# A change to a kernel

A Trainium2 kernel in raw Bass. Each change is traced through the code before it is run; then its result is given, and at the end why.

## The inputs

From the reference program:

~~~python
kernel_name = 'mk_xattn_seq_d4_seqx_r4_85a322'
~~~

The reference program's inputs, by name, type and shape:

~~~text
x: float32 [8, 112, 320]
ctx_2048: float32 [8, 375, 512]
fside_Bx4x4_0: float32 [8, 4, 4]
fside_S_0: float32 [112]
L0_xattn_to_q_w: float32 [320, 320]
L0_xattn_to_k_w: float32 [512, 320]
L0_xattn_to_v_w: float32 [512, 320]
L0_xattn_to_k_object_w: float32 [512, 320]
L0_xattn_to_v_object_w: float32 [512, 320]
L0_xattn_to_k_others_w: float32 [512, 320]
L0_xattn_to_v_others_w: float32 [512, 320]
L0_xattn_to_k_ip_w: float32 [512, 320]
L0_xattn_to_v_ip_w: float32 [512, 320]
L0_xattn_to_out_w: float32 [320, 320]
L0_xattn_to_out_b: float32 [320]
L1_xattn_w_q: float32 [320, 320]
L1_xattn_w_k: float32 [512, 320]
L1_xattn_w_v: float32 [512, 320]
L1_xattn_w_k_ip: float32 [512, 320]
L1_xattn_w_v_ip: float32 [512, 320]
L1_xattn_w_out: float32 [320, 320]
L1_xattn_b_out: float32 [320]
L2_xattn_Wq: float32 [320, 320]
L2_xattn_Wk: float32 [320, 512]
L2_xattn_Wv: float32 [320, 512]
L2_xattn_Wk_ip: float32 [320, 512]
L2_xattn_Wv_ip: float32 [320, 512]
L2_xattn_Wo: float32 [320, 320]
L2_xattn_bo: float32 [320]
L3_xattn_W_q: float32 [320, 320]
L3_xattn_W_k: float32 [512, 320]
L3_xattn_W_v: float32 [512, 320]
L3_xattn_W_k_ip: float32 [512, 320]
L3_xattn_W_v_ip: float32 [512, 320]
L3_xattn_W_out: float32 [320, 320]
L3_xattn_b_out: float32 [320]
~~~

## The kernel

This version passes the check below. Parts that the changes do not touch are left out, as marked.

~~~python
from contextlib import ExitStack
import concourse.bass as bass
from concourse import mybir
F32 = mybir.dt.float32
BF16 = mybir.dt.bfloat16
ACT = mybir.ActivationFunctionType
ALU = mybir.AluOpType
AX = mybir.AxisListType
B, SQ, C, T, CC = 8, 112, 320, 375, 512
H, D = 20, 16
SCALE = D ** -0.5
NEG = -10000.0
EPS = 1e-12
SEM_SCALE = 0.5
TXT = 77
MAIN = [367, 367, 375, 371]
SEGS = [[(0, TXT), (TXT, 367)], [(0, 367)], [(0, TXT), (TXT, 375)], [(0, 371)]]
SMALL = [[0, 1], [2, 3], [], [4]]
QUAD = [0, 1, 2, 3, 3]
NCK = CC // 128
NT = 3
COLS = [(0, 0), (128, 0), (192, 64)]
LAYERS = 4
UNITS = LAYERS * B
GROUPS = 5
CHUNKS = GROUPS * NT
VW = 22
ONE_COL, R_COL, N_COL = 16, 17, 21
KPARTS = [0, 0, 0, 1, 1, 2]
QPARTS = [0, 1, 2, 0, 1, 0]
# ... lines 31 to 36 stand in the diff
    [("K", 0), ("K", 1), ("K", 2), ("VT", 0), ("V", 0), ("V", 1), ("V", 2)],
    [("K", 0), ("K", 1), ("K", 2), ("V", 0), ("V", 1), ("V", 2), ("G", 0), ("G", 1), ("G", 2)],
# ... lines 39 to 41 left out
def layer(u):
    return u // B
def batch(u):
    return u % B
def rows_of(l, c):
    return min(128, MAIN[l] - 128 * c)
def small_groups(u):
    return len(SMALL[layer(u)])
def piece_base(u):
    return sum(len(PIECES[layer(v)]) for v in range(u))
def v_base(u):
    return sum(1 for v in range(u) for kind, _ in PIECES[layer(v)] if kind in ("V", "VT"))
def small_nth(u):
    return sum(1 for v in range(u + 1) if small_groups(v))
def small_dmas(u):
    return sum(small_groups(v) for v in range(u + 1))
def parts_of(u, p):
    kind, _ = PIECES[layer(u)][p]
    return 3 if kind == "K" and len(SEGS[layer(u)]) == 2 else 2
def weight(kind, u, n):
    l = layer(min(u, UNITS - 1))
    ns = len(SEGS[l])
    if kind == "kv":
        what, i = PIECES[l][n[0]]
        if what == "K":
            t0, t1 = SEGS[l][-1]
# ... lines 68 to 78 stand in the diff
    if 1 <= s <= UNITS:
        u = s - 1
        first, span = 0.16, 0.76
        for k in range(CHUNKS):
            steps.append((first + span * k / CHUNKS, "b", u, k))
# ... lines 84 to 105 left out
def tensor_order():
    order, now = [], 0.0
    for s in range(-1, UNITS + 2):
# ... lines 109 to 115 left out
        at = 0.0
        while due or fill:
            if due and (not fill or due[0][0] * length <= at):
                if not fill:
                    at = max(at, due[0][0] * length)
                step = due.pop(0)[1:]
            else:
                step = fill.pop(0)
# ... lines 124 to 127 left out
TENSOR = tensor_order()
def followers(rules, extra=()):
    steps = list(extra)
    for at, kind, u, n in TENSOR:
        for after, lag, called in rules:
# ... lines 133 to 136 left out
    return sorted(steps, key=lambda step: step[0])
def start_of(s):
    first = ("s", s, 0) if s < UNITS else ("b", s - 1, 0)
    return max(next(at for at, *step in TENSOR if tuple(step) == first) - 4.0, 0.0)
# ... lines 141 to 162 stand in the diff
        if kind == "g" or kind == "kv" and n[1] == 0:
            use = (kind, u, n if kind == "g" else n[0])
# ... lines 165 to 167 left out
                unfinished = last
        if kind == "kv" and n[1] == parts_of(u, n[0]) - 1:
# ... lines 170 to 176 stand in the diff
    with ExitStack() as ctx:
        def sb(name, shape, dt=F32):
            return ctx.enter_context(nc.sbuf_tensor(name, shape, dt))
        def sem(name):
            return ctx.enter_context(nc.semaphore(name))
        WA = {n: sb("wa_" + n, [128, NCK, C]) for n in ("k", "v", "kip", "vip")}
        WB = {n: sb("wb_" + n, [128, NCK, C]) for n in ("k", "v")}
        W = [WA, WB, WA, WB]
        WQ2 = sb("wq", [128, 2, NT, C])
        WO2 = sb("wo", [128, 2, NT, C])
        WQ = [WQ2[:, l % 2, :, :] for l in range(LAYERS)]
        WO = [WO2[:, l % 2, :, :] for l in range(LAYERS)]
        BIAS = sb("bias", [128, LAYERS, NT])
        BIAS3 = sb("bias_third", [128, LAYERS, NT])
        CT = [sb(f"ctx{p}", [128, NCK, T]) for p in range(2)]
# ... lines 192 to 201 stand in the diff
        VT = [sb(f"v_text{k}", [128, H, VW]) for k in range(3)]
        KC01 = sb("k_parts01", [128, 3, 2, T], BF16)
        KC = [KC01[:, :, 0, :], KC01[:, :, 1, :], sb("k_parts2", [128, 3, T], BF16)]
        KR = [sb(f"k_rest{t}", [128, T]) for t in range(NT)]
        QC = sb("q_parts", [128, 3, NT * SQ], BF16)
        QR = sb("q_rest", [128, NT * SQ])
        PT = [sb(f"probs{k}", [128, NT, 4 * SQ]) for k in range(2)]
        ZT = [sb(f"gp{k}", [128, 4 * SQ]) for k in range(2)]
# ... lines 210 to 216 stand in the diff
        SM = sb("small_scores", [SQ, 2, H, 4])
        SM3 = [sb(f"small_scores3{p}", [SQ, 1, H, 4]) for p in range(3)]
# ... lines 219 to 225 left out
        QS = sb("sem", [SQ, H, 4])
        PST = [sb(f"small_probs_t{p}", [80, 2, SQ]) for p in range(2)]
        VR = sb("small_v_rep", [80, 2, C])
        VB = sb("small_v_blk", [80, 2, C])
        ZR = sb("z_rec", [SQ, 2, H])
        OS = sb("o_sum", [SQ, C])
# ... lines 232 to 244 stand in the diff
        ANY = sb("any_inside", [SQ, B])
        IDN = sb("ident", [128, 128])
        HM = sb("head_mask", [80, C])
        GXY = sb("grid", [SQ, 2])
        IPM = sb("image_rows", [128, 2])
        SPM = sb("spatial", [SQ, 1])
        ONES = sb("ones", [128, 128])
        NSEL = sb("norm_select", [128, VW])
        SEG = sb("segments", [4, T], BF16)
        def bank(name):
            return ctx.enter_context(nc.psum_tensor(name, [128, 512], F32))
        SB_ = [bank("scores0"), bank("scores1")]
        ST = [bank("scores_t0"), bank("scores_t1")]
        KVB = [bank("kv0"), bank("kv1")]
        OT = bank("o_acc")
        MI = bank("misc")
        ALL_BANKS = SB_ + ST + KVB + [OT, MI]
# ... lines 262 to 275 stand in the diff
        q_ready, q1_ready, q_rest = sem("q_ready"), sem("q1_ready"), sem("q_rest")
        q2_ready, q3_ready = sem("q2_ready"), sem("q3_ready")
        k_packed = [sem("k_packed01"), sem("k_packed2")]
        q_packed = [sem("q_packed01"), sem("q_packed2")]
        s_ready, s_used = sem("s_ready"), sem("s_used")
        m_ready, m1_ready, m2_ready, m_packed = sem("m_ready"), sem("m1_ready"), sem("m2_ready"), sem("m_packed")
        st_ready, exp_done, pv_done, ot_used = sem("st_ready"), sem("exp_done"), sem("pv_done"), sem("ot_used")
        gp_ready, z_ready, z_used = sem("gp_ready"), sem("z_ready"), sem("z_used")
        sx_ready, se_ready, ps_ready = sem("sx_ready"), sem("se_ready"), sem("ps_ready")
        pst_ready, pst_copied, vr_in, vb_ready = sem("pst_ready"), sem("pst_copied"), sem("vr_in"), sem("vb_ready")
        sq_ready, sq_done = sem("sq_ready"), sem("sq_done")
        o2_ready, h_used, o_ready = sem("o2_ready"), sem("h_used"), sem("o_ready")
        otf_ready, otf_copied, y_ready, x_ready = sem("otf_ready"), sem("otf_copied"), sem("y_ready"), sem("x_ready")
        stored = sem("stored")
        dve_step = sem("dve_step")
        block = ctx.enter_context(nc.Block())
        @block.sync
        def _(sp):
            def load_w(name, dst, s):
                sp.dma_start(dst[:, :, :], ins[name].rearrange("(k p) c -> p k c", p=128)).then_inc(s, 16)
# ... lines 296 to 338 stand in the diff
                    if i == 1:
                        sp.dma_start(rows[:, 0:16, :], KC01[:, part, :, :]).then_inc(k_packed[0], 16)
                    else:
                        sp.dma_start(rows[:, 16:H, :], KC[2][64:128, part, :]).then_inc(k_packed[1], 16)
            def pack_q(u, part):
                if u > 2:
                    sp.wait_ge(st_ready, CHUNKS * (u - 2))
                sp.wait_ge([q1_ready, q2_ready, q3_ready][part], u + 1)
                for r in range(len(QPARTS)):
                    if QPARTS[r] == part:
                        rows = QP[u % 3][D * r:D * r + D, :, :]
                        sp.dma_start(rows[:, 0:16, :], QC[:, part, 0:2 * SQ]).then_inc(q_packed[0], 16)
                        sp.dma_start(rows[:, 16:H, :], QC[64:128, part, 2 * SQ:]).then_inc(q_packed[1], 16)
            def pack_m(u, part):
                sp.wait_ge([m1_ready, m2_ready][part], u + 1)
                for s in range(2):
                    row, first = PROWS + 2 * s + part, H * min(s, len(SEGS[layer(u)]) - 1)
                    sp.dma_start(QP[u % 3][row:row + 1, :, :], MP[first:first + H, part, :]).then_inc(m_packed, 16)
            for _, kind, u, n in SYNC:
                if kind == "k":
                    pack_k(u, n)
                elif kind in ("q1", "q2", "q3"):
# ... lines 361 to 404 stand in the diff
                kind, u, n = BEFORE[use]
                if kind == "g":
                    pe.wait_ge(z_ready, CHUNKS * (u - L3) + n + 1)
                    return
                what, i = PIECES[layer(u)][n]
# ... lines 410 to 416 left out
            def misc_free(use):
                if MISC_BEFORE[use] is None:
                    return
                kind, u = MISC_BEFORE[use]
                if kind == "Q":
                    pe.wait_ge(q_rest, u + 1)
                elif kind == "M":
                    pe.wait_ge(m2_ready, u + 1)
                elif kind == "t":
                    pe.wait_ge(pst_copied, small_nth(u))
                elif kind == "T":
# ... lines 428 to 433 stand in the diff
                dst = KVB[BANK["kv", u, p]]
# ... lines 435 to 442 stand in the diff
                if kind == "K":
                    c0 = COLS[i][0]
                    t0, t1 = SEGS[l][-1]
                    if part < 2:
                        w = W[l]["kip" if two else "k"]
                        for k in chunks:
# ... lines 449 to 454 stand in the diff
                elif kind == "VT":
                    for k in chunks:
                        last = mm(dst[0:TXT, 0:C], ct[:, k, 0:TXT], W[l]["v"][:, k, :],
                                  start=(k == 0), stop=(k == NCK - 1))
# ... lines 459 to 464 left out
                else:
                    r = rows_of(3, i)
                    for k in chunks:
                        last = mm(dst[0:r, 0:T - 128 * i], ct[:, k, 128 * i:128 * i + r], ct[:, k, 128 * i:T],
                                  start=(k == 0), stop=(k == NCK - 1))
                if part == parts_of(u, p) - 1:
                    last.then_inc(kv_ready, 1)
            def queries(u):
# ... lines 473 to 478 stand in the diff
                    pe.wait_ge(x_ready, u - B + 1)
                misc_free(("Q", u))
                for t, (c0, _) in enumerate(COLS):
# ... lines 482 to 484 left out
                last.then_inc(q_ready, 1)
# ... lines 486 to 497 left out
            def maxima(u):
                pe.wait_ge(s_used, (u + 1) * H)
                misc_free(("M", u))
                nc.tensor.transpose(MI[0:4 * H, 0:SQ], MX[:, :], IDN[0:SQ, 0:SQ]).then_inc(m_ready, 1)
            def small_t(u):
                pe.wait_ge(ps_ready, small_nth(u))
                misc_free(("t", u))
                for k in range(small_groups(u)):
                    last = nc.tensor.transpose(MI[0:80, k * 128:k * 128 + SQ],
                                               SP_[:, k, :, :].rearrange("p h n -> p (h n)"), IDN[0:SQ, 0:SQ])
                last.then_inc(pst_ready, 1)
# ... lines 509 to 516 stand in the diff
                n = u * CHUNKS + k
                r = rows_of(layer(u), c)
# ... lines 519 to 526 left out
            def back_values(u, g):
                l = layer(u)
                gn = u * GROUPS + g
                ns = len(SEGS[l])
                if g == 0:
                    pe.wait_ge(v_ready, v_base(u + 1))
                    pe.wait_ge(ones_ready, u + 1)
                    if l == 3:
# ... lines 535 to 540 stand in the diff
                    pe.wait_ge(exp_done, gn * NT + c + 1)
                    r = rows_of(l, c)
                    if c == 0 and ns == 2:
# ... lines 544 to 546 left out
                    for j in range(4):
                        last = mm(OT[32 * j:32 * j + VW, o0:o0 + SQ], VA[u % 3][0:r, c, 4 * g + j, :],
                                  pt[0:r, c, j * SQ:(j + 1) * SQ], start=(c == 0), stop=(c == 2 and l < 3),
                                  tile_position=(0, 32 * j))
# ... lines 551 to 605 left out
            for _, kind, u, n in TENSOR:
# ... lines 607 to 625 left out
                    final_heads(u)
                elif kind == "T":
# ... lines 628 to 633 stand in the diff
                return nc.scalar.activation(dst, src, ACT.Copy, scale=scale)
            def load_ctx(u):
                if u > 1:
                    act.wait_ge(kv_ready, piece_base(u - 1))
                act.dma_start(CT[u % 2][:, :, :], ins["ctx0" if layer(u) == 0 else "ctx1"][batch(u)]
                              .rearrange("(k p) t -> p k t", p=128)).then_inc(ctx_in[u % 2], 16)
            def load_x(b, s):
# ... lines 641 to 660 stand in the diff
                act.wait_ge(kv_ready, piece_base(u) + p + 1)
                if u:
                    act.wait_ge(k_packed[i // 2], 96 * u)
                copy(KC[i][:, 0, 0:m], KVB[BANK["kv", u, p]][:, 0:m]).then_inc(k1_ready, 1)
            def k_second(u, p):
# ... lines 666 to 668 left out
                copy(KC[i][:, 1, 0:m], KR[i][:, 0:m]).then_inc(k2_ready, 1)
            def v_copy(u, p):
                l = layer(u)
                kind, i = PIECES[l][p]
# ... lines 673 to 678 stand in the diff
                         src[0:TXT, 0:C].rearrange("p (h c) -> p h c", h=H)).then_inc(v_ready, 1)
                    return
                r = rows_of(l, i)
                copy(VA[u % 3][0:r, i, :, 0:D], src[0:r, 0:C].rearrange("p (h c) -> p h c", h=H),
                     scale=IPM[0:r, 1:2] if i == 0 and len(SEGS[l]) == 2 else 1.0).then_inc(v_ready, 1)
            def query_first(u):
                act.wait_ge(q_ready, u + 1)
# ... lines 686 to 701 left out
            def maxima(u):
                ns = len(SEGS[layer(u)])
# ... lines 704 to 712 left out
            def small_t(u):
                k = small_groups(u)
                act.wait_ge(pst_ready, small_nth(u))
                if u > 1:
                    act.wait_ge(otf_ready, u - 1)
                copy(PST[u % 2][:, 0:k, :], MI[0:80, 0:128 * k]
                     .rearrange("p (k q) -> p k q", k=k)[:, :, 0:SQ]).then_inc(pst_copied, 1)
# ... lines 720 to 729 stand in the diff
            def store(u):
                b = batch(u)
# ... lines 732 to 734 left out
                act.dma_start(out_t[b, 256:C, :], XT[64:128, 2, b, :]).then_inc(stored, 16)
            for _, kind, u, n in SCALAR:
# ... lines 737 to 759 left out
                elif kind == "T":
                    act.wait_ge(otf_ready, u + 1)
                    copy(OTF[:, :, :].rearrange("p t q -> p (t q)"), MI[:, 0:NT * SQ]).then_inc(otf_copied, 1)
                elif kind == "L":
                    load_ctx(u)
                elif kind == "l":
# ... lines 766 to 830 stand in the diff
                dve.wait_ge(k1_ready, 3 * u + i + 1)
                if u:
                    dve.wait_ge(k3_ready, 3 * (u - 1) + i + 1)
                v.tensor_tensor(KR[i][:, 0:m], KVB[BANK["kv", u, p]][:, 0:m], KC[i][:, 0, 0:m],
                                ALU.subtract).then_inc(k_rest, 1)
            def gram(u, p):
                i = PIECES[3][p][1]
                r, wd = rows_of(3, i), MAIN[3] - 128 * i
                src = KVB[BANK["kv", u, p]]
# ... lines 840 to 857 left out
            def max_of(u, h):
# ... lines 859 to 863 left out
                src = SB_[n % 2]
# ... lines 865 to 990 left out
            for _, kind, u, n in VECTOR:
# ... lines 992 to 1015 left out
                elif kind == "h2" and layer(u) == 3:
                    semantic(u)
                elif kind == "h3" and layer(u) == 3:
# ... lines 1019 to 1036 stand in the diff
                    last = g_.tensor_copy(KC[i][:, :, m + 4 * k:m + 4 * k + 4], KSM[:, :, grp, i, b, :])
                last.then_inc(k3_ready, 1)
            def ones(u):
# ... lines 1040 to 1043 left out
                g_.tensor_tensor(VA[u % 3][:, 0, :, ONE_COL:ONE_COL + 1], marks, marks, ALU.mult).then_inc(ones_ready, 1)
            def mask_small_v(u):
                if small_groups(u):
                    pool.wait_ge(vr_in, 16 * small_dmas(u))
                    if small_nth(u) > 1:
                        pool.wait_ge(otf_ready, max(w for w in range(u) if small_groups(w)) + 1)
# ... lines 1050 to 1052 left out
            for _, kind, u, n in POOL:
                if kind == "k":
                    k_third(u, n)
                elif kind == "one":
# ... lines 1057 to 1064 stand in the diff
    from concourse.bass_utils import run_bass_kernel_spmd
    def arr(name):
# ... lines 1067 to 1069 left out
    small = list(range(TXT, TXT + 8)) + list(range(T - 8, T))
# ... lines 1071 to 1098 left out
    biases = np.zeros((4, NT * 128), np.float32)
# ... lines 1100 to 1112 left out
    arrays, ins = {}, {}
# ... lines 1114 to 1116 left out
        ins[name] = nc.dram_tensor("in_" + name, a.shape, mybir.dt.from_np(a.dtype), kind="ExternalInput").ap()
# ... lines 1118 to 1121 left out
~~~

## The check

Each version is built for the chip and then run in the instruction-level simulator with its race detector on. The run must end, and the outputs must be finite and agree with the reference within bounds. A version can fail by a data race, a semaphore race, a deadlock, NaN or inf, wrong values, a read of memory that it has not written, or a refusal by the build. The simulator fills memory that was never written with NaN and refuses most reads of bytes that still belong to an earlier tile.

## Change 1, to the kernel above

~~~diff
--- before.py
+++ after.py
@@ -31,6 +31,7 @@
 PROWS = 16 * len(KPARTS)
 XROWS = PROWS + 4
 L3 = 3 * B
+SETUPS = [([0, 1], -1), ([2, 3], 2), ([4], 4)]
 PIECES = [
     [("K", 0), ("K", 1), ("K", 2), ("VT", 0), ("V", 0), ("V", 1), ("V", 2)],
     [("K", 0), ("K", 1), ("K", 2), ("V", 0), ("V", 1), ("V", 2)],
@@ -68,11 +69,17 @@
             return 0.8 if n[1] == 2 else (t1 - t0) / 300
         return (T - 128 * i) / 300 if what == "G" else 1.07
     return {"s": 0.17, "b": 0.22, "pv": 1.0 + 0.3 * (ns - 1), "g": 0.76 * (n % NT + 1), "n": 0.45, "M": 0.15,
-            "t": 0.3, "H": 0.6 * ns, "T": 0.7 + 0.5 * small_groups(min(u, UNITS - 1)), "R": 2.0, "Q": 2.0}[kind]
+            "t": 0.3, "H": 0.6 * ns, "T": 0.7 + 0.5 * small_groups(min(u, UNITS - 1)), "R": 2.0, "Q": 2.0,
+            "X": 2.5, "Xt": 0.4, "N": 0.3}[kind]
 def timed_steps(s):
     steps = []
     if s + 1 < UNITS:
-        steps.append((0.0 if s < 0 else 0.36, "Q", s + 1, 0))
+        steps.append((0.62 if s < 0 else 0.36, "Q", s + 1, 0))
+    for i, (_, slot) in enumerate(SETUPS):
+        if s == slot:
+            steps += [(0.66, "X", i, 0), (0.76, "Xt", i, 0)]
+    if s == 6:
+        steps.append((0.70, "N", 0, 0))
     if 0 <= s < UNITS:
         steps += [(0.13 + 0.80 * h / H, "s", s, h) for h in range(H)]
         steps.append((0.955, "M", s, 0))
@@ -141,22 +148,27 @@
 SCALAR = followers(
     [("K", 0.3, "c"), ("K", 1.6, "k"), ("V", 0.3, "v"), ("VT", 0.3, "vt"), ("Q", 0.3, "q1"), ("Q", 1.5, "q2"),
      ("b", 0.2, "e"), ("M", 0.3, "M"), ("M", 2.6, "m"), ("t", 0.3, "t"), ("T", 0.3, "T"), ("R", 1.2, "S"),
-     ("H", 2.6, "sq"), ("H", 6.0, "m3")],
+     ("H", 2.6, "sq"), ("H", 6.0, "m3"), ("X", 0.3, "X"), ("N", 1.0, "N")],
     [(start_of(u - 2) + 0.5, "L", u, 0) for u in range(2, UNITS)]
     + [(start_of(u + 1) + 8.0, "l", u, 0) for u in range(UNITS)])
 VECTOR = followers(
     [("K", 1.0, "k"), ("G", 0.2, "G"), ("Q", 0.9, "q1"), ("Q", 2.0, "q2"), ("s", 0.2, "s"), ("M", 0.8, "M"),
-     ("M", 1.5, "m"), ("M", 3.6, "e"), ("H", 0.3, "H"), ("H", 4.6, "h2"), ("H", 7.4, "h3"), ("R", 0.3, "R")]
-    + [("g", 0.2, "z"), ("pv", 0.2, "o"), ("n", 0.2, "o3")])
+     ("M", 1.5, "m"), ("M", 3.6, "e"), ("H", 0.3, "H"), ("H", 4.6, "h2"), ("H", 7.4, "h3"), ("R", 0.3, "R"),
+     ("Xt", 0.3, "Xt"), ("N", 0.3, "N"), ("g", 0.2, "z"), ("pv", 0.2, "o"), ("n", 0.2, "o3")],
+    [(0.0, "segments", 0, 0), (start_of(1) + 20.0, "mask", 0, 0)])
 POOL = followers(
     [("K", 2.3, "k")],
     [(start_of(u - 1) + 0.2, "one", u, 0) for u in range(1, UNITS)] + [(0.0, "one", 0, 0)]
     + [(start_of(u + 1) + 14.0, "w", u, 0) for u in range(UNITS)])
 SYNC = followers(
     [("K", 3.6, "k"), ("Q", 1.0, "q1"), ("Q", 2.1, "q2"), ("Q", 2.7, "q3"), ("M", 0.9, "M1"), ("M", 1.4, "M2")],
-    [(start_of(7) + 1.0, "W", 2, 0), (start_of(15) + 1.0, "W", 3, 0)]
+    [(start_of(0) + 1.0, "WS", 1, 0), (start_of(3) + 1.0, "WS", 2, 0), (start_of(5) + 1.0, "W", 1, 0)]
+    + [(start_of(7) + 1.0, "W", 2, 0), (start_of(15) + 1.0, "W", 3, 0)]
+    + [(0.0, "WO", 0, 0), (start_of(1) + 20.0, "WQ", 1, 0), (start_of(1) + 22.0, "WO", 1, 0)]
     + [(start_of(8 * l - 8) + 2.0, "WQ", l, 0) for l in (2, 3)]
-    + [(start_of(8 * l - 6) + 20.0, "WO", l, 0) for l in (2, 3)])
+    + [(start_of(8 * l - 6) + 20.0, "WO", l, 0) for l in (2, 3)]
+    + [(0.0, "rows", 0, 0), (start_of(0) + 0.8, "rows", 2, 0)]
+    + [(next(at for at, kind, u, _ in TENSOR if (kind, u) == ("X", i)) + 1.2, "small", i, 0) for i in range(3)])
 def banks():
     bank, before, held, last, unfinished = {}, {}, {}, 1, None
     for _, kind, u, n in TENSOR:
@@ -170,7 +182,7 @@
             unfinished = None
     return bank, before
 BANK, BEFORE = banks()
-MISC_USES = [(kind, u) for _, kind, u, _ in TENSOR if kind in ("Q", "M", "t", "T", "R")]
+MISC_USES = [(kind, u) for _, kind, u, _ in TENSOR if kind in ("Q", "M", "t", "T", "R", "X", "N")]
 MISC_BEFORE = {use: MISC_USES[i - 1] if i else None for i, use in enumerate(MISC_USES)}
 def build(nc, ins, out_t):
     dram_vs = nc.dram_tensor("small_v", (5, B, 4, C), F32, kind="Internal").ap()
@@ -192,10 +204,10 @@
         XT = sb("xt", [128, NT, B, SQ])
         KP_ALL = sb("k_packed", [128, 3 * H * T], BF16)
         KP = [KP_ALL[:, k * H * T:(k + 1) * H * T].rearrange("p (h t) -> p h t", h=H) for k in range(3)]
-        WS_NAMES = ["S0_k", "S0_v", "S1_k", "S1_v", "S2_k", "S2_v", "S4_k", "S4_v"]
-        KP32 = KP_ALL[:, :].bitcast(F32)
-        WS = {n: KP32[:, i * NCK * C:(i + 1) * NCK * C].rearrange("p (k c) -> p k c", k=NCK)
-              for i, n in enumerate(WS_NAMES)}
+        KP32 = KP_ALL[:, 2 * H * T:3 * H * T].bitcast(F32)
+        SPARE = [KP32[:, i * NCK * C:(i + 1) * NCK * C].rearrange("p (k c) -> p k c", k=NCK) for i in range(2)]
+        WS = {"S0_k": WB["k"], "S1_k": WB["v"], "S0_v": SPARE[0], "S1_v": SPARE[1],
+              "S2_k": WB["k"], "S2_v": WB["v"], "S4_k": WB["k"], "S4_v": WB["v"]}
         WS["S3_k"], WS["S3_v"] = WS["S2_k"], WS["S2_v"]
         QP = [sb(f"q_packed{p}", [128, H, SQ], BF16) for p in range(3)]
         VA = [sb(f"v{k}", [128, NT, H, VW]) for k in range(3)]
@@ -210,7 +222,6 @@
         GM_ALL = sb("gram", [128, 2304])
         GM = [[GM_ALL[:, k * GRAM_W + GRAM[j]:k * GRAM_W + GRAM[j] + MAIN[3] - 128 * j] for j in range(NT)]
               for k in range(3)]
-        SETUP = GM_ALL
         OTS = sb("o_heads", [128, GROUPS, 2, SQ])
         MX = sb("neg_max", [SQ, 4 * H])
         MP = sb("max_parts", [2 * H, 2, SQ], BF16)
@@ -232,13 +243,12 @@
         O2 = sb("o_second", [SQ, C])
         OTF = sb("o_t", [128, NT, SQ])
         KSM = sb("small_k_parts", [128, 3, 5, NT, B, 4], BF16)
-        KSR = SETUP[:, 1600:1600 + 5 * NT * B * 4]
-        CS = PT[0][:, :, :].rearrange("p c q -> p (c q)")[:, 0:NCK * 4 * B * 4] \
-            .rearrange("p (k g n) -> p k g n", k=NCK, g=4)
-        SQI = SETUP[:, 2080:2080 + NCK * B * 4].rearrange("p (k n) -> p k n", k=NCK)
+        CS = GM_ALL[:, 0:NCK * 4 * B * 4].rearrange("p (k g n) -> p k g n", k=NCK, g=4)
+        XS = GM_ALL[:, 512:512 + C]
+        KSR = GM_ALL[:, 832:832 + NT * 64].rearrange("p (t g n) -> p t g n", t=NT, g=2)
+        SQI = GM_ALL[:, 1024:1024 + NCK * B * 4].rearrange("p (k n) -> p k n", k=NCK)
+        SEG32 = GM_ALL[0:4, 1152:1152 + T]
         IPI = sb("ip_inv_norm", [SQ, B, 4])
-        VSB = SETUP[:, 0:2 * C].rearrange("p (k c) -> p k c", k=2)
-        SEG32 = SETUP[0:4, 2 * C:2 * C + T]
         BB = sb("boxes", [SQ, B, 4, 4])
         IN = sb("inside", [SQ, 4, B, 4])
         MSK = sb("ip_mask", [SQ, B, 2, 4])
@@ -262,14 +272,14 @@
         w_in = [sem(f"w_in{l}") for l in range(LAYERS)]
         wq_in = [sem(f"wq_in{l}") for l in range(LAYERS)]
         wo_in = [sem(f"wo_in{l}") for l in range(LAYERS)]
-        small_in, const_in, rows_in = sem("small_in"), sem("const_in"), sem("rows_in")
+        tokens_in, const_in, segments_in = sem("tokens_in"), sem("const_in"), sem("segments_in")
+        small_in, rows_in, rows2_in = [sem(f"small_in{i}") for i in range(3)], sem("rows_in"), sem("rows2_in")
         x_first, x_rest = sem("x_first"), sem("x_rest")
         ctx_in = [sem(f"ctx_in{p}") for p in range(2)]
-        zeroed, pads_zeroed, seg_ready = sem("zeroed"), sem("pads_zeroed"), sem("seg_ready")
-        ks_ready, ks_copy = sem("ks_ready"), sem("ks_copy")
-        vs_ready, vs_copied, vs_stored = sem("vs_ready"), sem("vs_copied"), sem("vs_stored")
-        ip_sq, ip_summed, ip_sqrt, ip_ready = sem("ip_sq"), sem("ip_summed"), sem("ip_sqrt"), sem("ip_ready")
-        setup_step = sem("setup_step")
+        zeroed, pads_zeroed, v_pads, seg_ready = sem("zeroed"), sem("pads_zeroed"), sem("v_pads"), sem("seg_ready")
+        xs_ready, xs_copied, xt_ready = sem("xs_ready"), sem("xs_copied"), sem("xt_ready")
+        ks_rest, ks_ready, vs_stored = sem("ks_rest"), sem("ks_ready"), sem("vs_stored")
+        ip_sq, ip_ready, ip_summed, ip_sqrt = sem("ip_sq"), sem("ip_ready"), sem("ip_summed"), sem("ip_sqrt")
         kv_ready = sem("kv_ready")
         k1_ready, k_rest, k2_ready, k3_ready = sem("k1_ready"), sem("k_rest"), sem("k2_ready"), sem("k3_ready")
         v_ready, ones_ready, g_ready = sem("v_ready"), sem("ones_ready"), sem("g_ready")
@@ -296,43 +306,44 @@
             def load_third(name, dst, s):
                 sp.dma_start(dst[:, 0:2, :], ins[name][0:256, :].rearrange("(k p) c -> p k c", p=128)).then_inc(s, 16)
                 sp.dma_start(dst[64:128, 2, :], ins[name][256:C, :]).then_inc(s, 16)
+            load_w("L0_kip", WA["kip"], w_in[0])
+            sp.dma_start(SEG32, ins["segments"]).then_inc(segments_in, 16)
+            load_w("L0_k", WA["k"], w_in[0])
             sp.dma_start(CS[:, :, :, :],
-                         ins["ctx_small"].rearrange("(k p) g n -> p k g n", p=128)).then_inc(small_in, 16)
-            for n in WS_NAMES:
-                load_w(n, WS[n], small_in)
+                         ins["ctx_small"].rearrange("(k p) g n -> p k g n", p=128)).then_inc(tokens_in, 16)
+            for n in ("S0_k", "S1_k"):
+                load_w(n, WS[n], small_in[0])
+            load_w("L0_v", WA["v"], w_in[0])
+            sp.wait_ge(pads_zeroed, 1)
+            load_third("L0_q", WQ[0], wq_in[0])
+            for n in ("S0_v", "S1_v"):
+                load_w(n, WS[n], small_in[0])
+            load_w("L0_vip", WA["vip"], w_in[0])
             sp.dma_start(IDN[:, :], ins["ident"]).then_inc(const_in, 16)
+            sp.dma_start(IPM[:, :], ins["image_rows"]).then_inc(const_in, 16)
+            sp.dma_start(BIAS[:, :, :], ins["biases"]).then_inc(const_in, 16)
+            sp.dma_start(BIAS3[64:128, :, :], ins["biases"][0:64, :, :]).then_inc(const_in, 16)
             sp.dma_start(HM[:, :], ins["head_mask"]).then_inc(const_in, 16)
             sp.dma_start(GXY[:, :], ins["grid"]).then_inc(const_in, 16)
-            sp.dma_start(IPM[:, :], ins["image_rows"]).then_inc(const_in, 16)
             sp.dma_start(SPM[:, :], ins["spatial"]).then_inc(const_in, 16)
             sp.dma_start(BB[:, :, :, :], ins["boxes"].rearrange("(o b) m c -> o b m c", o=1)
                          .to_broadcast([SQ, B, 4, 4])).then_inc(const_in, 16)
-            sp.dma_start(BIAS[:, :, :], ins["biases"]).then_inc(const_in, 16)
-            sp.dma_start(BIAS3[64:128, :, :], ins["biases"][0:64, :, :]).then_inc(const_in, 16)
-            sp.dma_start(SEG32, ins["segments"]).then_inc(const_in, 16)
-            for n in ("kip", "k", "v", "vip"):
-                load_w("L0_" + n, WA[n], w_in[0])
-            sp.wait_ge(pads_zeroed, 1)
-            load_third("L0_q", WQ[0], wq_in[0])
-            for n in ("k", "v"):
-                load_w("L1_" + n, WB[n], w_in[1])
-            load_third("L0_o", WO[0], wo_in[0])
-            load_third("L1_q", WQ[1], wq_in[1])
-            load_third("L1_o", WO[1], wo_in[1])
-            sp.wait_ge(vs_copied, 2)
-            flat_vs = dram_vs.rearrange("g b n c -> (g b n) c")
-            sp.dma_start(flat_vs[0:128, :], VSB[:, 0, :]).then_inc(vs_stored, 16)
-            sp.dma_start(flat_vs[128:160, :], VSB[0:32, 1, :]).then_inc(vs_stored, 16)
-            sp.wait_ge(ks_ready, 1)
-            sp.wait_ge(seg_ready, 1)
-            for k in range(3):
+            def pack_rows(k, s):
                 sp.dma_start(KP[k][PROWS:XROWS, :, :],
-                             SEG[:, :].rearrange("p (o t) -> p o t", o=1).to_broadcast([4, H, T])).then_inc(rows_in, 16)
+                             SEG[:, :].rearrange("p (o t) -> p o t", o=1).to_broadcast([4, H, T])).then_inc(s, 16)
+            def store_small(i):
+                groups = SETUPS[i][0]
+                n = 32 * len(groups)
+                sp.wait_ge(xs_copied, i + 1)
+                sp.dma_start(dram_vs.rearrange("g b n c -> (g b n) c")[32 * groups[0]:32 * groups[0] + n, :],
+                             XS[n:2 * n, :]).then_inc(vs_stored, 16)
             def pack_k(u, i):
                 if i == 0:
                     return
                 if u > 2:
                     sp.wait_ge(st_ready, CHUNKS * (u - 2))
+                elif u == 2:
+                    sp.wait_ge(xs_ready, 1)
                 sp.wait_ge(k3_ready, 3 * u + i + 1)
                 for r, part in enumerate(KPARTS):
                     rows = KP[u % 3][D * r:D * r + D, :, :]
@@ -361,44 +372,64 @@
                     pack_q(u, int(kind[1]) - 1)
                 elif kind in ("M1", "M2"):
                     pack_m(u, int(kind[1]) - 1)
+                elif kind == "rows":
+                    sp.wait_ge(seg_ready, 1)
+                    if u == 0:
+                        pack_rows(0, rows_in)
+                        pack_rows(1, rows_in)
+                    else:
+                        sp.wait_ge(xs_ready, 1)
+                        pack_rows(2, rows2_in)
+                elif kind == "WS":
+                    sp.wait_ge(xs_ready, u)
+                    for name in (["S2_k", "S2_v"], ["S4_k", "S4_v"])[u - 1]:
+                        load_w(name, WS[name], small_in[u])
+                elif kind == "small":
+                    store_small(u)
                 elif kind == "W":
-                    sp.wait_ge(kv_ready, piece_base(B * (u - 1)))
+                    if u == 1:
+                        sp.wait_ge(xs_ready, 3)
+                    else:
+                        sp.wait_ge(kv_ready, piece_base(B * (u - 1)))
                     for name in W[u]:
                         load_w(f"L{u}_{name}", W[u][name], w_in[u])
                 elif kind == "WQ":
-                    sp.wait_ge(q_ready, B * (u - 1))
+                    if u > 1:
+                        sp.wait_ge(q_ready, B * (u - 1))
                     load_third(f"L{u}_q", WQ[u], wq_in[u])
                 elif kind == "WO":
-                    sp.wait_ge(y_ready, B * (u - 1))
+                    if u > 1:
+                        sp.wait_ge(y_ready, B * (u - 1))
                     load_third(f"L{u}_o", WO[u], wo_in[u])
             sp.wait_ge(stored, 32 * B)
         @block.tensor
         def _(pe):
             mm = nc.tensor.matmul
-            pe.wait_ge(zeroed, 1)
-            pe.wait_ge(small_in, 16 * (1 + len(WS_NAMES)))
-            for g in range(5):
+            def small_setup(i):
+                groups = SETUPS[i][0]
+                names = [(g, f"S{g}_{what}") for what in ("k", "v") for g in groups]
+                if i == 0:
+                    pe.wait_ge(tokens_in, 16)
+                pe.wait_ge(small_in[i], [64, 32, 32][i])
+                misc_free(("X", i))
+                for k in range(NCK):
+                    for j, (g, name) in enumerate(names):
+                        last = mm(MI[32 * j:32 * j + 32, 0:C], CS[:, k, QUAD[g], :], WS[name][:, k, :],
+                                  start=(k == 0), stop=(k == NCK - 1), tile_position=(0, 32 * j))
+                last.then_inc(xs_ready, 1)
+            def small_setup_t(i):
+                n = 32 * len(SETUPS[i][0])
+                if i == 0:
+                    pe.wait_ge(const_in, 16 * CONSTS)
+                pe.wait_ge(xs_copied, i + 1)
                 for t, (c0, _) in enumerate(COLS):
-                    for k in range(NCK):
-                        last = mm(MI[:, (g * NT + t) * 32:(g * NT + t) * 32 + 32], WS[f"S{g}_k"][:, k, c0:c0 + 128],
-                                  CS[:, k, QUAD[g], :], start=(k == 0), stop=(k == NCK - 1))
-            last.then_inc(ks_ready, 1)
-            for k in range(NCK):
-                for g in range(4):
-                    last = mm(ALL_BANKS[0][32 * g:32 * g + 32, 0:C], CS[:, k, QUAD[g], :], WS[f"S{g}_v"][:, k, :],
-                              start=(k == 0), stop=(k == NCK - 1), tile_position=(0, 32 * g))
-            last.then_inc(vs_ready, 1)
-            for k in range(NCK):
-                last = mm(ALL_BANKS[1][0:32, 0:C], CS[:, k, QUAD[4], :], WS["S4_v"][:, k, :],
-                          start=(k == 0), stop=(k == NCK - 1))
-            last.then_inc(vs_ready, 1)
-            pe.wait_ge(ip_sq, 1)
-            mm(ALL_BANKS[5][0:SQ, 0:NCK * 32], ONES[:, 0:SQ], SQI[:, :, :].rearrange("p k n -> p (k n)"),
-               start=True, stop=True).then_inc(ip_ready, 1)
-            pe.wait_ge(const_in, 16 * CONSTS)
-            pe.wait_ge(setup_step, SETUP_STEPS)
-            pe.wait_ge(vs_copied, 2)
-            pe.wait_ge(pads_zeroed, 1)
+                    last = nc.tensor.transpose(MI[:, C + 64 * t:C + 64 * t + n], XS[0:n, c0:c0 + 128], IDN[0:n, 0:n])
+                last.then_inc(xt_ready, 1)
+            def token_norms():
+                pe.wait_ge(ip_sq, 1)
+                misc_free(("N", 0))
+                mm(MI[0:SQ, 0:NCK * 32], ONES[:, 0:SQ], SQI[:, :, :].rearrange("p k n -> p (k n)"),
+                   start=True, stop=True).then_inc(ip_ready, 1)
             def kv_bank_free(use):
                 if BEFORE[use] is None:
                     return
@@ -428,6 +459,10 @@
                     pe.wait_ge(otf_copied, u + 1)
                 elif kind == "R":
                     pe.wait_ge(x_ready, u + 1)
+                elif kind == "X":
+                    pe.wait_ge(ks_rest, u + 1)
+                elif kind == "N":
+                    pe.wait_ge(ip_summed, 1)
             def kv_piece(u, p, part):
                 l, ct = layer(u), CT[u % 2]
                 kind, i = PIECES[l][p]
@@ -435,8 +470,10 @@
                 if part == 0:
                     if p == 0:
                         pe.wait_ge(ctx_in[u % 2], 16 * (u // 2 + 1))
-                        if batch(u) == 0:
-                            pe.wait_ge(w_in[l], 16 * len(W[l]))
+                    if u == 0:
+                        pe.wait_ge(w_in[0], {"K": 16, "VT": 48, "V": 64}[kind])
+                    elif batch(u) == 0 and p == 0:
+                        pe.wait_ge(w_in[l], 16 * len(W[l]))
                     kv_bank_free(("kv", u, p))
                 chunks = range(2 * part, 2 * part + 2)
                 two = len(SEGS[l]) == 2
@@ -449,6 +486,8 @@
                             last = mm(dst[:, t0:t1], w[:, k, c0:c0 + 128], ct[:, k, t0:t1],
                                       start=(k == 0), stop=(k == NCK - 1))
                     else:
+                        if u == 0:
+                            pe.wait_ge(w_in[0], 32)
                         for k in range(NCK):
                             last = mm(dst[:, 0:TXT], W[l]["k"][:, k, c0:c0 + 128], ct[:, k, 0:TXT],
                                       start=(k == 0), stop=(k == NCK - 1))
@@ -473,6 +512,8 @@
                 l, b = layer(u), batch(u)
                 if b == 0:
                     pe.wait_ge(wq_in[l], 32)
+                if u == 0:
+                    pe.wait_ge(pads_zeroed, 1)
                 if l == 0:
                     pe.wait_ge(x_first if b == 0 else x_rest, 32 if b == 0 else 32 * (B - 1))
                 else:
@@ -509,8 +550,10 @@
             def back_scores(u, k):
                 g, c = k // NT, k % NT
                 if k == 0:
-                    if u < 3:
-                        pe.wait_ge(rows_in, 48)
+                    if u == 0:
+                        pe.wait_ge(rows_in, 32)
+                    elif u == 2:
+                        pe.wait_ge(rows2_in, 16)
                     pe.wait_ge(m_packed, 64 * (u + 1))
                     if u:
                         pe.wait_ge(h_used, u)
@@ -535,6 +578,9 @@
                         pe.wait_ge(g_ready, 3 * (u - L3 + 1))
                 if gn:
                     pe.wait_ge(ot_used, gn)
+                else:
+                    pe.wait_ge(zeroed, 1)
+                    pe.wait_ge(v_pads, 1)
                 o0 = (ns - 1) * SQ
                 pt = PT[gn % 2]
                 for c in range(NT):
@@ -628,6 +674,12 @@
                     final_transpose(u)
                 elif kind == "R":
                     final_project(u)
+                elif kind == "X":
+                    small_setup(u)
+                elif kind == "Xt":
+                    small_setup_t(u)
+                elif kind == "N":
+                    token_norms()
         @block.scalar
         def _(act):
             def copy(dst, src, scale=1.0):
@@ -641,20 +693,22 @@
                 act.dma_start(XT[:, 0:2, b, :], ins["x_t"][b, 0:256, :]
                               .rearrange("(k p) q -> p k q", p=128)).then_inc(s, 16)
                 act.dma_start(XT[64:128, 2, b, :], ins["x_t"][b, 256:C, :]).then_inc(s, 16)
-            act.wait_ge(const_in, 16 * CONSTS)
-            act.wait_ge(vs_ready, 1)
-            copy(VSB[:, 0, :], ALL_BANKS[0][:, 0:C]).then_inc(vs_copied, 1)
-            act.wait_ge(vs_ready, 2)
-            copy(VSB[0:32, 1, :], ALL_BANKS[1][0:32, 0:C]).then_inc(vs_copied, 1)
-            act.wait_ge(ip_summed, 1)
-            flat_ipi = IPI[:, :, :].rearrange("p b n -> p (b n)")
-            nc.scalar.activation(flat_ipi, flat_ipi, ACT.Sqrt).then_inc(ip_sqrt, 1)
             load_ctx(0)
+            load_x(0, x_first)
             load_ctx(1)
-            act.wait_ge(pads_zeroed, 1)
-            load_x(0, x_first)
             for b in range(1, B):
                 load_x(b, x_rest)
+            def setup_copy(i):
+                n = 64 * len(SETUPS[i][0])
+                act.wait_ge(xs_ready, i + 1)
+                if i:
+                    act.wait_ge(xt_ready, i)
+                    act.wait_ge(vs_stored, 16 * i)
+                copy(XS[0:n, :], MI[0:n, 0:C]).then_inc(xs_copied, 1)
+            def token_roots():
+                flat_ipi = IPI[:, :, :].rearrange("p b n -> p (b n)")
+                act.wait_ge(ip_summed, 1)
+                nc.scalar.activation(flat_ipi, flat_ipi, ACT.Sqrt).then_inc(ip_sqrt, 1)
             def k_first(u, p):
                 i = PIECES[layer(u)][p][1]
                 m = MAIN[layer(u)]
@@ -673,6 +727,8 @@
                 act.wait_ge(kv_ready, piece_base(u) + p + 1)
                 if u > 2:
                     act.wait_ge(pv_done, GROUPS * (u - 2))
+                elif u == 0:
+                    act.wait_ge(const_in, 16 * CONSTS)
                 src = KVB[BANK["kv", u, p]]
                 if kind == "VT":
                     copy(VT[u % 3][0:TXT, :, 0:D],
@@ -720,10 +776,10 @@
             def load_small_v(u):
                 if not small_groups(u):
                     return
-                if small_nth(u) == 1:
-                    act.wait_ge(vs_stored, 32)
-                else:
+                if small_nth(u) > 1:
                     act.wait_ge(vb_ready, small_nth(u) - 1)
+                if batch(u) == 0:
+                    act.wait_ge(vs_stored, 16 * [1, 2, 2, 3][layer(u)])
                 for k, g in enumerate(SMALL[layer(u)]):
                     act.dma_start(VR[:, k, :], dram_vs[g, batch(u)].rearrange("(o n) c -> o n c", o=1)
                                   .to_broadcast([H, 4, C])).then_inc(vr_in, 16)
@@ -766,65 +822,63 @@
                     load_small_v(u)
                 elif kind == "S" and layer(u) == 3:
                     store(u)
+                elif kind == "X":
+                    setup_copy(u)
+                elif kind == "N":
+                    token_roots()
         @block.vector
         def _(dve):
             v = nc.vector
             steps = [0]
-            def setup(instruction):
-                steps[0] += 1
-                instruction.then_inc(setup_step, 1)
-                dve.wait_ge(setup_step, steps[0])
-            for bank_ in ALL_BANKS:
-                setup(v.memset(bank_[:, :], 0.0))
-            for buf in [MX[:, :], QC[:, :, :], QR[:, :], KC01[:, :, :, :], KC[2][:, :, :], OTF[:, :, :]] \
-                    + [VA[k][:, :, :, :] for k in range(3)] + [VT[k][:, :, :] for k in range(3)]:
-                setup(v.memset(buf, 0.0))
-            for k in range(3):
-                setup(v.memset(VA[k][:, :, :, ONE_COL:ONE_COL + 1], 1.0))
-                setup(v.memset(VT[k][:, :, ONE_COL:ONE_COL + 1], 1.0))
-            setup(v.memset(NSEL[:, :], 0.0))
-            setup(v.memset(NSEL[:, N_COL:N_COL + 1], 1.0))
-            setup(v.memset(ONES[:, :], 1.0))
-            v.memset(SM[:, :, :, :], 0.0).then_inc(zeroed, 1)
-            dve.wait_ge(small_in, 16 * (1 + len(WS_NAMES)))
-            for k in range(NCK):
-                ip = CS[:, k, QUAD[4], :]
-                last = v.tensor_tensor(SQI[:, k, :], ip, ip, ALU.mult)
-                if k < NCK - 1:
-                    setup(last)
-            last.then_inc(ip_sq, 1)
-            dve.wait_ge(const_in, 16 * CONSTS)
-            v.tensor_copy(SEG[:, :], SEG32).then_inc(seg_ready, 1)
-            edges = [(0, 0, ALU.is_le), (1, 1, ALU.is_le), (2, 0, ALU.is_ge), (3, 1, ALU.is_ge)]
-            for k, (edge, axis, op) in enumerate(edges):
-                setup(v.tensor_scalar(IN[:, k, :, :], BB[:, :, :, edge], GXY[:, axis:axis + 1], None, op))
-            for k in range(1, 4):
-                setup(v.tensor_tensor(IN[:, 0, :, :], IN[:, 0, :, :], IN[:, k, :, :], ALU.mult))
-            setup(v.tensor_scalar(MSK[:, :, 1, :], IN[:, 0, :, :], -NEG, NEG, ALU.mult, ALU.add))
-            setup(v.tensor_reduce(ANY[:, :], IN[:, 0, :, :], AX.X, ALU.max))
-            setup(v.tensor_scalar(MSK[:, :, 0, :], ANY[:, :].rearrange("p (b o) -> p b o", o=1).to_broadcast([SQ, B, 4]),
-                                  NEG, None, ALU.mult))
-            dve.wait_ge(ks_ready, 1)
-            flat = [KSM[:, part, :, :, :, :].rearrange("p g t b n -> p (g t b n)") for part in range(3)]
-            src = MI[:, 0:5 * NT * 32]
-            setup(v.tensor_copy(flat[0], src))
-            setup(v.tensor_tensor(KSR[:, :], src, flat[0], ALU.subtract))
-            setup(v.tensor_copy(flat[1], KSR[:, :]))
-            v.tensor_tensor(flat[2], KSR[:, :], flat[1], ALU.subtract).then_inc(ks_copy, 1)
-            dve.wait_ge(ip_ready, 1)
-            flat_ipi = IPI[:, :, :].rearrange("p b n -> p (b n)")
-            v.tensor_reduce(flat_ipi, ALL_BANKS[5][0:SQ, 0:NCK * 32].rearrange("p (k n) -> p n k", k=NCK),
-                            AX.X, ALU.add).then_inc(ip_summed, 1)
-            dve.wait_ge(ip_sqrt, 1)
-            setup(v.tensor_scalar(flat_ipi, flat_ipi, EPS, None, ALU.max))
-            setup(v.reciprocal(flat_ipi, flat_ipi))
-            assert steps[0] == SETUP_STEPS, steps[0]
-            dve.wait_ge(vs_stored, 32)
-            steps[0] = 0
             def step(instruction):
                 steps[0] += 1
                 instruction.then_inc(dve_step, 1)
                 dve.wait_ge(dve_step, steps[0])
+            step(v.memset(OT[:, :], 0.0))
+            step(v.memset(MX[:, :], 0.0))
+            step(v.memset(NSEL[:, :], 0.0))
+            step(v.memset(NSEL[:, N_COL:N_COL + 1], 1.0))
+            step(v.memset(ONES[:, :], 1.0))
+            v.memset(SM[:, :, :, :], 0.0).then_inc(zeroed, 1)
+            dve.wait_ge(zeroed, 1)
+            def segments():
+                dve.wait_ge(segments_in, 16)
+                v.tensor_copy(SEG[:, :], SEG32).then_inc(seg_ready, 1)
+            def box_mask():
+                dve.wait_ge(const_in, 16 * CONSTS)
+                edges = [(0, 0, ALU.is_le), (1, 1, ALU.is_le), (2, 0, ALU.is_ge), (3, 1, ALU.is_ge)]
+                for k, (edge, axis, op) in enumerate(edges):
+                    step(v.tensor_scalar(IN[:, k, :, :], BB[:, :, :, edge], GXY[:, axis:axis + 1], None, op))
+                for k in range(1, 4):
+                    step(v.tensor_tensor(IN[:, 0, :, :], IN[:, 0, :, :], IN[:, k, :, :], ALU.mult))
+                step(v.tensor_scalar(MSK[:, :, 1, :], IN[:, 0, :, :], -NEG, NEG, ALU.mult, ALU.add))
+                step(v.tensor_reduce(ANY[:, :], IN[:, 0, :, :], AX.X, ALU.max))
+                step(v.tensor_scalar(MSK[:, :, 0, :], ANY[:, :].rearrange("p (b o) -> p b o", o=1)
+                                     .to_broadcast([SQ, B, 4]), NEG, None, ALU.mult))
+                dve.wait_ge(tokens_in, 16)
+                ip = CS[:, :, QUAD[4], :]
+                v.tensor_tensor(SQI[:, :, :], ip, ip, ALU.mult).then_inc(ip_sq, 1)
+            def small_keys(i):
+                groups = SETUPS[i][0]
+                n = len(groups)
+                dve.wait_ge(xt_ready, i + 1)
+                src = MI[:, C:C + NT * 64].rearrange("p (t g n) -> p t g n", t=NT, g=2)[:, :, 0:n, :]
+                parts = [KSM[:, part, groups[0]:groups[0] + n, :, :, :].rearrange("p g t b n -> p t g (b n)")
+                         for part in range(3)]
+                rest = KSR[:, :, 0:n, :]
+                step(v.tensor_copy(parts[0], src))
+                v.tensor_tensor(rest, src, parts[0], ALU.subtract).then_inc(ks_rest, 1)
+                dve.wait_ge(ks_rest, i + 1)
+                step(v.tensor_copy(parts[1], rest))
+                v.tensor_tensor(parts[2], rest, parts[1], ALU.subtract).then_inc(ks_ready, 1)
+            def token_norms():
+                flat_ipi = IPI[:, :, :].rearrange("p b n -> p (b n)")
+                dve.wait_ge(ip_ready, 1)
+                v.tensor_reduce(flat_ipi, MI[0:SQ, 0:NCK * 32].rearrange("p (k n) -> p n k", k=NCK),
+                                AX.X, ALU.add).then_inc(ip_summed, 1)
+                dve.wait_ge(ip_sqrt, 1)
+                step(v.tensor_scalar(flat_ipi, flat_ipi, EPS, None, ALU.max))
+                step(v.reciprocal(flat_ipi, flat_ipi))
             def k_remainder(u, p):
                 i = PIECES[layer(u)][p][1]
                 m = MAIN[layer(u)]
@@ -1019,18 +1073,34 @@
                     small_norm(u)
                 elif kind == "R":
                     result(u)
+                elif kind == "segments":
+                    segments()
+                elif kind == "mask":
+                    box_mask()
+                elif kind == "Xt":
+                    small_keys(u)
+                elif kind == "N":
+                    token_norms()
         @block.gpsimd
         def _(pool):
             g_ = nc.gpsimd
             g_.memset(XT[0:64, 2, :, :], 0.0)
             g_.memset(WO2[0:64, :, 2, :], 0.0)
             g_.memset(WQ2[0:64, :, 2, :], 0.0).then_inc(pads_zeroed, 1)
-            pool.wait_ge(ks_copy, 1)
+            for k in range(3):
+                g_.memset(VA[k][:, :, :, R_COL:VW], 0.0)
+                g_.memset(VT[k][:, :, R_COL:VW], 0.0)
+                g_.memset(VT[k][:, :, ONE_COL:ONE_COL + 1], 1.0)
+                last = g_.memset(VA[k][:, 1:NT, :, ONE_COL:ONE_COL + 1], 1.0)
+            last.then_inc(v_pads, 1)
+            pool.wait_ge(v_pads, 1)
             pool.wait_ge(const_in, 16 * CONSTS)
             def k_third(u, p):
                 l, b = layer(u), batch(u)
                 i = PIECES[l][p][1]
                 m = MAIN[l]
+                if b == 0 and SMALL[l]:
+                    pool.wait_ge(ks_ready, [1, 2, 2, 3][l])
                 pool.wait_ge(k2_ready, 3 * u + i + 1)
                 last = g_.tensor_tensor(KC[i][:, 2, 0:m], KR[i][:, 0:m], KC[i][:, 1, 0:m], ALU.subtract)
                 for k, grp in enumerate(SMALL[l]):
@@ -1057,8 +1127,7 @@
                     ones(u)
                 elif kind == "w":
                     mask_small_v(u)
-CONSTS = 9
-SETUP_STEPS = 47
+CONSTS = 8
 def kernel(**inputs):
     import numpy as np
     import concourse.bacc as bacc
~~~

### Trace

1. Hunks in order.
- `SETUPS` is added; `weight` gains X, Xt, N; `timed_steps` places X/Xt at 0.66/0.76 in slots -1, 2, 4 and N in slot 6, and moves the first Q to 0.62.
- Follower lists: ACT, DVE and SP receive setup, segment, mask, row and weight steps.
- `MISC_USES` now includes X and N (bank MI).
- `WS` moves to `WB` and to `SPARE` inside KP[2]. CS moves into `GM_ALL`, where XS, KSR, SQI and SEG32 lie at their new offsets.
- Semaphores: `tokens_in`, `segments_in`, `small_in[3]`, `rows2_in`, `v_pads`, `xs_*`, `xt_ready`, `ks_rest` are added.
- SP: preamble reordered; `pack_rows`, `store_small`, WS, W 1 added; `pack_k` at u == 2 waits.
- PE: setup becomes `small_setup`, `small_setup_t`, `token_norms`; `kv_piece` waits on partial counts of `w_in[0]`; rows, pads and zero waits move.
- ACT: setup copies become steps; the const wait moves to `v_copy`; `load_small_v` waits on `vs_stored` per layer.
- DVE: most memsets go; mask, keys and norms become steps.
- Pool: memsets VA/VT pads; `k_third` waits on `ks_ready`. CONSTS is 8.

2. Layout. CS takes 4*4*32 = 512 columns (0:512), XS 512:832, KSR 832:1024, SQI 1024:1152, SEG32 1152:1527, within 2304 and disjoint. SPARE needs 2*1280 = 2560 fp32; KP[2] holds 7500 bf16 = 3750 fp32, starting at byte 30000, a multiple of 4. No overlap.

3. Constants. `const_in` DMAs: ident, image_rows, biases, BIAS3, head_mask, grid, spatial, boxes: 8, matching CONSTS.

4. X arithmetic. For i = 0 the four outputs are MI rows 0:32 to 96:128, columns 0:320, each its own quadrant, so each `start=(k == 0)` clears only its quadrant's bits. Rows 0:64 are keys, 64:128 values. `copy(XS[0:n, :], ...)` has n = 128; the store takes XS[64:128] into 64 DRAM rows from 32*0. For i = 1 the store starts at row 64; for i = 2, XS[32:64] goes to row 128. Correct. Transposes land at MI columns 320, 384, 448, ending at 512, one bank. DVE reads `p t g n` with g = 0:n, matching the KSM view. Values close.

5. Ordering in MI. Does Xt write while ACT reads? `pe.wait_ge(xs_copied, i + 1)` closes it. Does the next MI user overwrite keys? `pe.wait_ge(ks_rest, u + 1)` follows both PSUM reads on DVE. A misc use placed between X and Xt would deadlock PE on `ks_rest`. In slot -1 the printed timed steps are Q 0.62, X 0.66, Xt 0.76, so none falls between. In slots 2 and 4 the times of t, T, R are left out and cannot be checked.

6. XS reuse. X1's copy waits `xt_ready` 1 and `vs_stored` 16, covering both readers. Stores are therefore serialized: store i cannot start before `xs_copied` i + 1, which needs 16*i. The `vs_stored` waits 16, 32, 48 are each, where ACT first meets them, a full total of what can be in flight; layer 1's wait of 32 in `load_small_v` repeats the 32 that ACT has already waited for in `setup_copy`. Closed.

7. WS reuse. `small_in[0]` gets four loads and waits 64; `[1]` and `[2]` get two and wait 32. WS 1 waits `xs_ready` 1 before overwriting WB, WS 2 waits 2, and W 1 waits 3. KP[2]: rows 2 and `pack_k` at u == 2 both wait `xs_ready` 1, after X0's last read. Closed.

8. Deadlock at start. Pool's `k_third(0,0)` waits `ks_ready` 1; SP's `pack_k(0,1)` then waits `k3_ready`. Xt0 needs `xs_copied` 1 from ACT, and X0 needs only preamble DMAs and `q_rest` 1. `vs_stored` is not needed for i = 0, so SP blocked in `pack_k` does not hold X0 or Xt0. DVE's `k3_ready` wait applies only when u > 0. No cycle is seen in printed lines.

9. Removed memsets. KC columns: ACT and Pool fill 0:m for three parts, and k_third copies all parts for m onward: 367+8, 375, 371+4 all equal 375. OTF is written whole by the T copy from MI. VA columns 0:16 come from v_copy, 16 in chunk 0 from `ones`, 16 in chunks 1 and 2 from Pool, and 17:22 from Pool; PE waits `v_pads` before the first product. OT, MX, SM, NSEL and ONES are still set. The readers in ST and SB are left out, so full coverage of banks is not shown there. MSK is now written at start_of(1) + 20; its readers are left out too.

10. `w_in[0]`. SP issues, without waiting for any of these loads in between:
`load_w("L0_kip", WA["kip"], w_in[0])`, then SEG32 on another semaphore, then `load_w("L0_k", WA["k"], w_in[0])`, and later "L0_v" and "L0_vip" on the same semaphore. Each adds 16, total 64. The earlier wait was `16 * len(W[l])`, the total of all loads. The new wait is `pe.wait_ge(w_in[0], {"K": 16, "VT": 48, "V": 64}[kind])`, plus `pe.wait_ge(w_in[0], 32)` before the text part.

Does 16 mean kip has landed? For K 0 part 0, PE reads WA["kip"]. The Trainium skill (DMA page) states that a DMA's 16 is a sum of +1s from engines that finish independently, that completion is not FIFO per issuing engine, and that two in-flight DMAs sharing a semaphore can fill each other's count. Kip and k each span 128 partitions over 16 engines. Count 16 can be, for example, 12 engines of kip and 4 of k, with four engines' partitions of kip still unwritten. Nothing else orders kip before the matmul: `ctx_in[0]` belongs to ACT's load of CT.

The `pads_zeroed` wait on SP comes after "L0_v" is issued, so kip, k and v can all be in flight together. Likewise 32 can be met by k and v increments, and 48 by v and vip. Only 64 is a true total.

11. Is this pattern elsewhere in this version? `small_in[i]`, `tokens_in`, `segments_in`, `rows_in` 32, `rows2_in` 16, `x_first` 32, `x_rest`, `const_in` 128 and `wq_in` 32 all wait on complete totals. `w_in[0]` is the only new semaphore use that waits below the sum in flight without its engine having waited for that count before.

12. Pool neighbours: `last.then_inc(v_pads, 1)` follows twelve memsets on one queue, each core taking its own partitions in order; `pool.wait_ge(v_pads, 1)` stands before `ones`. `tensor_copy` and `memset` touch SBUF only. Legal.

13. Weighing. Layout, counts, stores and reuse close. Steps 5 and 9 leave unseen lines that cannot carry a verdict. The open fault is step 10: a wait of 16 that increments of several unordered DMAs can satisfy, first met at K 0 of unit 0. It is a semaphore race in kind, with the possible stale read of kip as its consequence. Should the simulator complete the DMAs of one queue in order and its detector accept that, the version would pass; the forecast is a semaphore race.

Verdict before the run: it fails with a semaphore race (chance of passing: 27 in 100).

### Result

The version failed with a semaphore race.

~~~text
SemaphoreRace: PE (I-1392) waits for semaphore $100 w_in0 >= 16, which can be met by SP (I-52) (incremented it to 16) and also by SP (I-58) (incremented it to 48): on hardware the wait may pass after either.
~~~

## Trying a fix

Step 10 found it: the message's PE wait `w_in0 >= 16` is the K wait on `w_in[0]`, where any of four unordered SP loads can supply counts; SP I-58's increment to 48 shows that. Each weight needs its own count, so the 32 and 48 waits are mended too.

~~~diff
--- before.py
+++ after.py
@@ -270,5 +270,5 @@
         MI = bank("misc")
         ALL_BANKS = SB_ + ST + KVB + [OT, MI]
-        w_in = [sem(f"w_in{l}") for l in range(LAYERS)]
+        w_in = [{n: sem("w_in0_" + n) for n in WA}] + [sem(f"w_in{l}") for l in range(1, LAYERS)]
         wq_in = [sem(f"wq_in{l}") for l in range(LAYERS)]
         wo_in = [sem(f"wo_in{l}") for l in range(LAYERS)]
@@ -307,17 +307,17 @@
                 sp.dma_start(dst[:, 0:2, :], ins[name][0:256, :].rearrange("(k p) c -> p k c", p=128)).then_inc(s, 16)
                 sp.dma_start(dst[64:128, 2, :], ins[name][256:C, :]).then_inc(s, 16)
-            load_w("L0_kip", WA["kip"], w_in[0])
+            load_w("L0_kip", WA["kip"], w_in[0]["kip"])
             sp.dma_start(SEG32, ins["segments"]).then_inc(segments_in, 16)
-            load_w("L0_k", WA["k"], w_in[0])
+            load_w("L0_k", WA["k"], w_in[0]["k"])
             sp.dma_start(CS[:, :, :, :],
                          ins["ctx_small"].rearrange("(k p) g n -> p k g n", p=128)).then_inc(tokens_in, 16)
             for n in ("S0_k", "S1_k"):
                 load_w(n, WS[n], small_in[0])
-            load_w("L0_v", WA["v"], w_in[0])
+            load_w("L0_v", WA["v"], w_in[0]["v"])
             sp.wait_ge(pads_zeroed, 1)
             load_third("L0_q", WQ[0], wq_in[0])
             for n in ("S0_v", "S1_v"):
                 load_w(n, WS[n], small_in[0])
-            load_w("L0_vip", WA["vip"], w_in[0])
+            load_w("L0_vip", WA["vip"], w_in[0]["vip"])
             sp.dma_start(IDN[:, :], ins["ident"]).then_inc(const_in, 16)
             sp.dma_start(IPM[:, :], ins["image_rows"]).then_inc(const_in, 16)
@@ -472,5 +472,6 @@
                         pe.wait_ge(ctx_in[u % 2], 16 * (u // 2 + 1))
                     if u == 0:
-                        pe.wait_ge(w_in[0], {"K": 16, "VT": 48, "V": 64}[kind])
+                        for name in {"K": ("kip",), "VT": ("v",), "V": ("v", "vip")}[kind]:
+                            pe.wait_ge(w_in[0][name], 16)
                     elif batch(u) == 0 and p == 0:
                         pe.wait_ge(w_in[l], 16 * len(W[l]))
@@ -488,5 +489,5 @@
                     else:
                         if u == 0:
-                            pe.wait_ge(w_in[0], 32)
+                            pe.wait_ge(w_in[0]["k"], 16)
                         for k in range(NCK):
                             last = mm(dst[:, 0:TXT], W[l]["k"][:, k, c0:c0 + 128], ct[:, k, 0:TXT],
~~~

Each of the four semaphores receives one load's 16, so no other load can satisfy a wait, and the three early starts survive. Three more semaphores are used, a small risk. The larger risk is a hidden fault: the removed bank memsets have left-out readers, and XS lies in GM_ALL, which `gram` reuses without a direct wait on the third store. Later SP transfers on the same rings probably order that read, so a pass is likelier than not. Chance of passing: 77 in 100.

The patched version passed the check.

The run confirms that the partial waits on `w_in[0]` were the only fault the check meets; nothing was run on a chip. The patch cures it and keeps the separate early waits. At `V` it also names `"v"`, which the old 64 included. The forecast's doubt over `gram` and XS rests partly on left-out lines, as does "probably order"; a pass does not prove the order on a chip.

## Why change 1 failed

The deciding rule is on the Trainium skill's DMA page: the engines of a DMA finish independently, completion is not FIFO per issuing engine, and in-flight DMAs sharing a semaphore can fill each other's count.

The kernel before the change shared the same semaphore but waited for `16 * len(W[l])`, 64, the full total. By the rule a chip could multiply by stale weights (not run).

The trace in hindsight. Step 10 decided it: a wait of 16 on a semaphore that several unordered loads raise. Its mixture of 12 kip and 4 k increments is one valid case.

Step 10 is false in "48 by v and vip": those two add at most 32. A 48 without all of v needs increments of kip and k too.

Steps 5 and 9 rested on left-out lines (the times of t, T and R, the readers of the banks and of MSK). The patched version keeps all of that code and passed, which settles those doubts for the simulator. Step 13 named no second fault, and the run showed none.

To carry over. When a change replaces one wait for the total of several DMAs on a semaphore by waits for partial counts, check whether those DMAs can be in flight together. If so, give each DMA, or each group of DMAs that is waited for as a whole, its own semaphore, or issue the later DMA only after a wait for the full count of the earlier ones.
